# A change to a kernel

A Trainium2 kernel in raw Bass. Each change is traced through the code before it is run; then its result is given, and at the end why.

## The inputs

From the reference program:

~~~python
kernel_name = 'mk_xattn_seq_d2_seqx_r2_f949a3'
~~~

The reference program's inputs, by name, type and shape:

~~~text
x: float32 [8, 100, 640]
ctx_2048: float32 [8, 722, 1024]
fside_S_0: float32 [100]
L0_xattn_Wq: float32 [640, 640]
L0_xattn_Wk: float32 [640, 1024]
L0_xattn_Wv: float32 [640, 1024]
L0_xattn_Wk_ip: float32 [640, 1024]
L0_xattn_Wv_ip: float32 [640, 1024]
L0_xattn_Wo: float32 [640, 640]
L0_xattn_bo: float32 [640]
L1_xattn_Wq: float32 [640, 640]
L1_xattn_Wk: float32 [1024, 640]
L1_xattn_Wv: float32 [1024, 640]
L1_xattn_Wk_ip: float32 [1024, 640]
L1_xattn_Wv_ip: float32 [1024, 640]
L1_xattn_Wout: float32 [640, 640]
L1_xattn_bout: float32 [640]
~~~

## The kernel

This version passes the check below. Parts that the changes do not touch are left out, as marked.

~~~python
from contextlib import ExitStack
import concourse.bass as bass
import numpy as np
from concourse import mybir
ALU = mybir.AluOpType
ACT = mybir.ActivationFunctionType
AX = mybir.AxisListType
F32 = mybir.dt.float32
F16 = mybir.dt.float16
BF16 = mybir.dt.bfloat16
I32 = mybir.dt.int32
P = 128
B, S, C, CC = 8, 100, 640, 1024
TOK = 722
H, D = 20, 32
TEXT = 77
IP = TOK - TEXT
LAYERS = 2
HG = P // D
G = H // HG
KT = CC // P
CT = C // P
# ... lines 23 to 25 left out
TW = ODDS + B * TEXT
TT = 5
# ... lines 28 to 36 left out
VS = 2 * D + 2
PW = Q4 + 32
MT = B * S // 2
STEPS = B * G
QK = KT // 4
QW = QK * C
CH = KT * IP // 2
CB = 10400
# ... lines 45 to 59 left out
def xattn_pair_kernel(nc, ctx_d, text_d, x_d, w_d, wq_d, wo_d, bias_d, mask_d, const_d, sel_d, kd, qd, vd, cd, out_d):
    with ExitStack() as stack:
        def sb(name, shape, dt):
            return stack.enter_context(nc.sbuf_tensor(name, shape, dt))
        def psum(name, shape, dt=F32):
            return stack.enter_context(nc.psum_tensor(name, shape, dt))
        def sem(name):
            return stack.enter_context(nc.semaphore(name))
        w_hl = sb("w_hl", [P, 2, 2, KT, C], F16)
        cbuf = sb("cbuf", [P, 2, CB], F16)
        raw = sb("raw", [P, KT * TW], F32)
        t_hl = sb("t_hl", [P, 2, KT, TW], F16)
        qo = sb("qo", [P, CT, B * S], F32)
        extra = sb("extra", [P, CT * MT], F32)
        def c_part(b, m):
            return cbuf[:, b, m * KT * IP:(m + 1) * KT * IP].rearrange("p (k t) -> p k t", k=KT)
        ctx_raw = raw[:, 0:KT * IP].rearrange("p (k t) -> p k t", k=KT)
        text_raw = raw[:, :].rearrange("p (k t) -> p k t", k=KT)
# ... lines 78 to 87 stand in the diff
                 QPW, G * TEXT]
        ends = [int(e) for e in np.cumsum([0] + sizes)]
        text_w = 2 * 2 * KT * C // 2
        kt_w, vt_w = B * IPO, G * HG * VS // 2
        arena = sb("arena", [P, max(ends[-1], text_w + 2 * kt_w + 2 * vt_w)], F32)
        vst, prob, acc, khl, odd_sc, pp, qhl, kp, qp, kthl = (arena[:, a:b] for a, b in zip(ends, ends[1:]))
        vst = vst.bitcast(F16).rearrange("p (b t h v) -> p b t h v", b=2, t=NT + 1, h=HG)
        prob = prob.rearrange("p (r q) -> p r q", r=3)
        acc = acc[0:S].rearrange("s (b h d) -> s b h d", b=2, h=HG)
# ... lines 97 to 108 left out
        semq = [raw[0:S, n * IP:(n + 1) * IP] for n in range(2)]
        ti = raw[:, 2 * IP:3 * IP]
        sem_lo = [raw[0:S, 3 * IP + n * SW // 2:3 * IP + (n + 1) * SW // 2].bitcast(F16) for n in range(2)]
        junk = raw[0:S, 3 * IP + SW:3 * IP + SW + (IP + 1) // 2].bitcast(BF16)[:, 0:IP]
# ... lines 113 to 119 left out
        bias = sb("bias", [P, LAYERS, CT], F32)
        mask = sb("mask", [S, LAYERS], F32)
# ... lines 122 to 137 left out
        qs = sb("qs", [P, 6], F32)
        qparts = sb("qparts", [P, 2 * CT], F32)
        oinv = sb("oinv", [P, 1], F32)
        odd_both = sb("odd_both", [P, C], F32)
        odd_v, odd_in = odd_both[0:ODDS], odd_both
        rs = sb("rs", [P, 2, 8], F32)
        sm = sb("sm", [S, 4], F32)
        proj = psum("proj", [P, 2, 512])
        bankA, bankB = proj[:, 0, :], proj[:, 1, :]
        banks = (bankA, bankB)
        rows = psum("rows", [P, 2, 512])
        rows_h = rows[:, 0, :].bitcast(F16)
        rows_f = rows[:, :, :].rearrange("p b c -> p (b c)")
# ... lines 151 to 157 stand in the diff
        w_in = [sem(f"w_in{n}") for n in range(8)]
        w_parts, w_chain, w_high, w_low = sem("w_parts"), sem("w_chain"), sem("w_high"), sem("w_low")
        ctx_in, ctx_parts, ctx_chain, ctx_high, ctx_scaled = ((sem("ctx_in0"), sem("ctx_in1")), sem("ctx_parts"), sem("ctx_chain"),
                                                              sem("ctx_high"), sem("ctx_scaled"))
        ctx_low = (sem("ctx_low_even"), sem("ctx_low_odd"))
        c_out, c_load = (sem("c_out0"), sem("c_out1")), (sem("c_load0"), sem("c_load1"))
        bank_full, bank_free = (sem("bank_full0"), sem("bank_full1")), (sem("bank_free0"), sem("bank_free1"))
        kt_high, kt_low, kt_out = sem("kt_high"), sem("kt_low"), (sem("kt_out0"), sem("kt_out1"))
        vt_high, vt_low, vt_out = sem("vt_high"), sem("vt_low"), (sem("vt_out0"), sem("vt_out1"))
        tile_pads, odd_unit_ok, odd_at, odd_scaled, odd_placed = (sem("tile_pads"), sem("odd_unit_ok"), sem("odd_at"),
                                                                  sem("odd_scaled"), sem("odd_placed"))
        q_parts, q_chain, q_hi_ok, q_lo_ok, qw_out = (sem("q_parts"), sem("q_chain"), sem("q_hi_ok"), sem("q_lo_ok"),
                                                      sem("qw_out"))
        qp_in, kp_in, vt_in = ((sem(f"{n}0"), sem(f"{n}1")) for n in ("qp_in", "kp_in", "vt_in"))
        kthl_in = sem("kthl_in")
        row_full, row_free = sem("row_full"), sem("row_free")
        k_full, k_high, k_low, kw_out = sem("k_full"), sem("k_high"), sem("k_low"), sem("kw_out")
        v_full, v_high, v_low = sem("v_full"), sem("v_high"), sem("v_low")
        units_ok, scale_steps, row_scale, back_ok, zeroed, pads = (sem("units_ok"), sem("scale_steps"), sem("row_scale"),
                                                                   sem("back_ok"), sem("zeroed"), sem("pads"))
        probs, semq_ok, sem_ok, mxh_ok = sem("probs"), sem("semq_ok"), sem("sem_ok"), sem("mxh_ok")
        sem_chain, unit_ok = sem("sem_chain"), sem("unit_ok")
        sem_turned, s_sum = sem("sem_turned"), sem("s_sum")
        s_full, p_high, p_low = sem("s_full"), sem("p_high"), (sem("p_low_dve"), sem("p_low_pool"))
        pv_tile, pv_read, norm, o_sum = sem("pv_tile"), sem("pv_read"), sem("norm"), sem("o_sum")
        y_out = sem("y_out")
# ... lines 184 to 204 left out
        for l in range(LAYERS):
# ... lines 206 to 211 left out
            first_use += [("vt", l, t, c) for t in range(TT) for c in range(2)] + [("odd", l, 0, c) for c in range(2)]
        first_use += [("out", LAYERS - 1, half, c) for half in range(2) for c in range(CT)]
# ... lines 214 to 218 left out
        def bank_filled(eng, *name):
            n = USE[name]
            eng.wait_ge(bank_full[n % 2], n // 2 + 1)
            return banks[n % 2], bank_free[n % 2]
        def bank_done(eng, *name):
            n = USE[name]
            eng.wait_ge(bank_free[n % 2], n // 2 + 1)
        row_names = []
# ... lines 227 to 233 stand in the diff
                for g in range(G):
                    u = l * STEPS + i * G + g
                    ahead = l and i < B - 1
                    row_names += [("ctx", i + 1)] if l == 0 and g == 1 and i < B - 1 else []
                    row_names += [(("logit", "pT", "semq")[g - 2], i + 1)] if ahead and g >= 2 else []
                    row_names += [("oT", u - 1)] if u % STEPS else []
                    row_names += [("ti", i + 1)] if ahead and g == 3 else []
                    row_names += [("semT", i + 1)] if ahead and g == 4 else []
                    if u + 1 < (l + 1) * STEPS:
                        row_names += [("max", u + 1, h) for h in range(HG)] + [("shift", u + 1)]
        row_names.append(("oT", LAYERS * STEPS - 1))
        ROW = {name: n for n, name in enumerate(row_names)}
# ... lines 246 to 259 left out
        block = stack.enter_context(nc.Block())
        @block.sync
        def _(sp):
# ... lines 263 to 295 left out
            def load_half(r, h):
                if r:
                    split_done(sp, r - 1)
                sp.dma_start(raw[:, h * CH:(h + 1) * CH], ctx_d[r][:, h * CH:(h + 1) * CH]).then_inc(ctx_in[h], 16)
            def store_half(r, m):
                split_done(sp, r)
                a, b = 2 * m * CH, 2 * (m + 1) * CH
                sp.dma_start(cd[r][:, a:b], cbuf[:, r % 2, a:b]).then_inc(c_out[r % 2], 16)
            def fetch_half(i, m):
                a, b = 2 * m * CH, 2 * (m + 1) * CH
                sp.wait_ge(c_out[i % 2], placed(i, 32))
                sp.wait_ge(v_full, 2 * (LAYERS - 1) * STEPS + 2 * G * (i - 1))
                sp.dma_start(cbuf[:, i % 2, a:b], cd[i][:, a:b]).then_inc(c_load[i % 2], 16)
            def bulk(l, i, g):
                if l == 0:
# ... lines 311 to 318 left out
                    if g == 1 and i == 1:
                        sp.dma_start(x_first, x_d[0]).then_inc(x_in[0], 16)
                    if g == 2 and i == B - 2:
                        split_done(sp, B - 1)
                        sp.dma_start(wo[0], wo_d[0]).then_inc(wo_in, 16)
                    if g == 3 and i == B - 2:
                        sp.dma_start(x_raw, x_d[1]).then_inc(x_in[1], 16)
                    if g == 2 and i == B - 1:
                        sp.wait_ge(c_out[0], 32 * B // 2)
                        sp.dma_start(wq, wq_d[1]).then_inc(wq_in, 16)
                else:
                    if g == 4 and i < B - 2:
                        fetch_half(i + 2, 0)
                    if g == 0 and 0 < i < B - 1:
                        fetch_half(i + 1, 1)
# ... lines 334 to 343 stand in the diff
                sp.wait_ge(s, KT // 2)
            for h in range(2):
                load_half(0, h)
            for l in range(LAYERS):
                for g in range(G):
                    sp.wait_ge(kt_low, 2 * (G * l + g) + 2)
                    for m in range(2):
                        sp.dma_start(kd[:, g, :, m, 0:IPO].rearrange("b p t -> p b t"),
                                     kt[g % 2][:, m]).then_inc(kt_out[g % 2], 16)
                for t in range(TT):
                    n = min(P, B * TEXT - t * P)
                    sp.wait_ge(vt_low, 2 * (TT * l + t) + 2)
# ... lines 356 to 386 left out
            for half in range(2):
                for c in range(CT):
                    bank_done(sp, "out", 1, half, c)
                    sp.dma_start(out_d[half][:, c], xq[1][half][:, c, :]).then_inc(y_out, 16)
            sp.wait_ge(y_out, 16 * 2 * CT)
        @block.tensor
        def _(pe):
            def linear(weight, src, *name):
# ... lines 395 to 406 stand in the diff
                    else:
                        pe.wait_ge(x_in[half], 16)
                linear(wq, xq[l][half], "q", l, half, c)
            def out_tile(l, half, c):
                if c == 0:
                    row_done(pe, "oT", (l + 1) * STEPS - 1 - (0 if half else STEPS // 2))
                    if half == 0:
                        pe.wait_ge(wo_in, 16 * (l + 1))
                        pe.wait_ge(v_low, 2 * (l + 1) * STEPS)
                linear(wo[l], qo[:, :, half * MT:(half + 1) * MT], "out", l, half, c)
            def pairs(out, x, w, ks=range(KT), each_k=None):
                for k in ks:
                    if each_k:
                        each_k(k)
                    for m, (a, b) in enumerate(((0, 0), (0, 1), (1, 0))):
                        mm = nc.tensor.matmul(out, x[a](k), w[b](k), start=(k == 0 and m == 0),
                                              stop=(k == KT - 1 and m == 2))
                return mm
# ... lines 425 to 432 left out
            def turn(src, chain, n, *name):
                pe.wait_ge(chain, n)
                row_ready(pe, *name)
                nc.tensor.transpose(rows[:, 0, 0:P], src[:, 0:1].to_broadcast([P, P]), ident).then_inc(row_full, 1)
            def weight_turn(l, m):
                turn(ws, w_chain, 5 * (4 * l + m) + 1, "w", l, m)
            def kt_unit(l, g):
                if g == 0:
                    pe.wait_ge(w_low, 16 * l + 4)
                    if l == 0:
                        for s in t_low:
                            pe.wait_ge(s, KT // 2)
                for c in range(2):
                    bank, full = bank_ready(pe, "kt", l, g, c)
                    a = ODDS + c * 4 * TEXT
                    pairs(bank[:, 0:4 * TEXT], text_weights(0, g * P, (g + 1) * P), texts(a, a + 4 * TEXT)
                          ).then_inc(full, 1)
            def vt_unit(l, t):
                if t == 0:
                    pe.wait_ge(w_low, 16 * l + 8)
                for c in range(2):
                    bank, full = bank_ready(pe, "vt", l, t, c)
                    a = ODDS + t * P
                    b = min(a + P, TW)
                    pairs(bank[0:b - a, 0:C // 2], texts(a, b), text_weights(1, c * C // 2, (c + 1) * C // 2)
                          ).then_inc(full, 1)
            def odd_unit(l):
                pe.wait_ge(w_low, 16 * (l + 1))
                pe.wait_ge(k_low, 2 * l * STEPS + 4)
                for c in range(2):
                    bank, full = bank_ready(pe, "odd", l, 0, c)
                    pairs(bank[:, 0:C // 2], texts(0, P), ip_weights(1, c * C // 2, (c + 1) * C // 2)
                          ).then_inc(full, 1)
            def context_ready(r, k):
                if r < B:
                    pe.wait_ge(ctx_low[k % 2], r * (KT // 2) + k // 2 + 1)
                elif k == 0:
                    pe.wait_ge(c_load[r % 2], placed(r % B, 32))
            def k_part(n, c, half):
# ... lines 472 to 474 left out
                elif half == 0:
# ... lines 476 to 479 left out
                mm = pairs(banks[c][:, 0:w], ip_weights(0, g * P, (g + 1) * P), ips(r, a, a + w), ks, each)
                if half:
                    mm.then_inc(k_full, 1)
            def v_tile(n, t):
# ... lines 484 to 490 left out
                mm = pairs(banks[c][:, at:at + P], ips(r, a, a + P), ip_weights(1, g * P, (g + 1) * P))
                if t >= 4:
                    mm.then_inc(v_full, 1)
# ... lines 494 to 504 left out
            def max_turn(n):
                pe.wait_ge(mxh_ok, 2 * n + 2)
                row_ready(pe, "shift", n)
                for h in range(HG):
                    mm = nc.tensor.transpose(rows_h[:, h * S:(h + 1) * S], mxh[:, 4 * h:4 * h + P], ident16[0:S, 0:S])
                mm.then_inc(row_full, 1)
            def score_tile(u, j):
# ... lines 512 to 519 left out
                for h in range(HG):
                    mm = nc.tensor.matmul(st[:, j % 2, h * S:(h + 1) * S], kp[:, u % 2, h, a:b],
                                          qp[:, r % 2, q_col(g, h):q_col(g, h) + S], start=alone or h == 0,
                                          stop=alone)
                if not alone:
# ... lines 525 to 527 left out
                    for m, part in enumerate((sem_hi[:, r % 2], sem_lo[r % 2])):
                        mm = nc.tensor.matmul(st[:, j % 2, 0:Q4].rearrange("p (h q) -> p h q", h=HG), part[:, a:b],
                                              unit[:, r % 2].unsqueeze(1).to_broadcast([S, HG, S]),
                                              start=False, stop=m == 1)
                mm.then_inc(s_full, 1)
            def weigh(u, j):
# ... lines 534 to 539 left out
                for part, t in ((0, 0), (1, 1)) if j == 0 else ((1, j + 1),):
                    for h in range(HG):
                        for m, p in enumerate((p_hi, p_lo)):
                            mm = nc.tensor.matmul(pv[:, part, h * VS + m * D:(h + 1) * VS], p[:, j, h * S:h * S + P],
                                                  vst[:, u % 2, t, h, m * D:], start=(t < 2 and h == 0 and m == 0),
                                                  stop=(t in (0, NT) and h == HG - 1 and m == 1))
                mm.then_inc(pv_tile, 1)
# ... lines 547 to 551 left out
            def logits(i):
# ... lines 553 to 556 left out
                for g in range(G):
                    for m, (a, b) in enumerate(((0, 0), (0, 1), (1, 0))):
                        mm = nc.tensor.matmul(rows[:, 0, 0:TEXT], qhl[:, a, g * S:g * S + P], kthl[:, b, g, :],
                                              start=(g == 0 and m == 0), stop=(g == G - 1 and m == 2))
                mm.then_inc(row_full, 1)
# ... lines 562 to 565 left out
            def text_ip(i):
# ... lines 567 to 571 left out
                for c, at, (s, e) in ((0, IPO, (0, cut)), (1, 0, (cut, IP))):
                    mm = pairs(rows[0:b - a, c, at:at + e - s], texts(a, b), ips(B + i, s, e))
                mm.then_inc(row_full, 1)
            def semantic(i):
# ... lines 576 to 578 left out
                for c, at, (s, e) in ((0, IPO, (0, cut)), (1, 0, (cut, IP))):
                    mm = nc.tensor.matmul(rows[0:S, c, at:at + e - s], pT[:], ti[0:TEXT, s:e], start=True, stop=True)
                mm.then_inc(row_full, 1)
            def turn_semantic(i):
                pe.wait_ge(semq_ok, i + 1)
                row_ready(pe, "semT", i)
                for n, j in enumerate(ADDED):
                    a = ip_cols(j)[0] - IPO
                    mm = nc.tensor.transpose(rows[:, 0, n * S:(n + 1) * S], semq[i % 2][:, a:a + P], ident[0:S, 0:S])
                mm.then_inc(row_full, 1)
            def window(l, i, g):
# ... lines 590 to 595 left out
                else:
                    out_tile(l, 0, 2)
# ... lines 598 to 600 left out
                if l == 0 and g == 1 and i < B - 1:
                    turn(cs, ctx_chain, 5 * (i + 1) + 1, "ctx", i + 1)
# ... lines 603 to 609 left out
                else:
                    out_tile(l, 0, 3)
                score_tile(u, 2)
                if ahead and g == 2:
                    logits(i + 1)
                weigh(u, 0)
                if more:
                    v_tile(n, 4)
                score_tile(u, 3)
                if u % STEPS:
                    o_turn(u - 1)
# ... lines 621 to 627 stand in the diff
                if ahead and g == 4:
                    turn_semantic(i + 1)
                score_tile(u, 4)
                weigh(u, 2)
# ... lines 632 to 637 stand in the diff
                    k_part(k, 0, 0)
                else:
                    out_tile(l, 0, 0)
                weigh(u, 3)
                max_scores(n, 1)
                if more2:
                    k_part(k, 0, 1)
                weigh(u, 4)
                max_scores(n, 2)
                if more2:
                    k_part(k, 1, 0)
                else:
                    out_tile(l, 0, 1)
                weigh(u, 5)
                max_scores(n, 3)
                if more2:
                    k_part(k, 1, 1)
                max_turn(n)
            def first_step(l):
                u = l * STEPS
# ... lines 658 to 667 stand in the diff
            for c in range(CT):
                q_tile(0, 1, c)
            kt_unit(0, 0)
            weight_turn(0, 1)
            for g in range(1, G):
                kt_unit(0, g)
            weight_turn(0, 2)
            vt_unit(0, 0), vt_unit(0, 1)
            turn(cs, ctx_chain, 1, "ctx", 0)
            vt_unit(0, 2)
            turn(qs, q_chain, 1, "q", 0)
            vt_unit(0, 3), vt_unit(0, 4)
            for c in range(2):
                bank_done(pe, "vt", 0, TT - 1, c)
# ... lines 682 to 696 left out
            q_tile(1, 0, 0)
            o_turn(STEPS - 1)
            q_tile(1, 0, 1)
            weight_turn(1, 0)
            for c in range(2, CT):
                q_tile(1, 0, c)
            for c in range(CT):
                out_tile(0, 1, c)
# ... lines 705 to 717 stand in the diff
            for c in range(2):
                k_part(STEPS, c, 0), k_part(STEPS, c, 1)
            pe.wait_ge(pads, 2)
            logits(0)
            for c in range(2):
                k_part(STEPS + 1, c, 0), k_part(STEPS + 1, c, 1)
            odd_unit(1)
            for c in range(2):
# ... lines 726 to 737 left out
            for c in range(CT):
                out_tile(1, 1, c)
        @block.scalar
        def _(act):
            def load_quarter(l, m, q):
                if m >= 2:
                    act.wait_ge(w_low, 16 * l + (0, 0, 0, 8)[m] + q + 1)
                elif l:
# ... lines 746 to 749 left out
            def split_weight(l, m, qs=range(4)):
                act.wait_ge(w_chain, 5 * (4 * l + m) + 5)
                if m == 3:
                    act.wait_ge(w_low, 16 * l + 8)
                for q in qs:
                    a = q * QK
                    out = tw[:, 0, m] if m < 2 else w_hl[:, 0, m - 2]
                    nc.scalar.activation(out[:, a:a + QK, :].rearrange("p k c -> p (k c)"), slots[slot(m, q)], ACT.Copy,
                                         scale=wscale[:, ORDER[m]:ORDER[m] + 1]).then_inc(w_high, 1)
# ... lines 759 to 771 left out
            def fetch_context(i):
                act.wait_ge(c_out[i % 2], placed(i, 32))
                act.dma_start(cbuf[:, i % 2, 0:2 * KT * IP], cd[i]).then_inc(c_load[i % 2], 32)
            def q_tile(l, half, c):
                bank, free = bank_filled(act, "q", l, half, c)
                nc.scalar.activation(qo[:, c, half * MT:(half + 1) * MT], bank[:, 0:MT], ACT.Copy).then_inc(free, 1)
            def q_split(r):
                act.wait_ge(q_chain, 5 * (r // B) + 5)
                need(act, qw_out, 16 * r)
                if r > B:
                    row_done(act, "logit", r - B - 1)
                nc.scalar.activation(qhl[:, 0, 0:G * S].rearrange("p (g q) -> p g q", g=G), q_rows(r),
                                     ACT.Copy, scale=qs[:, 4:5]).then_inc(q_hi_ok, 1)
            def kt_unit(l, g):
                n = G * l + g
                if g < 2:
                    act.wait_ge(tile_pads, l + 1)
                for c in range(2):
                    bank, _ = bank_filled(act, "kt", l, g, c)
                    if c == 0 and g >= 2:
                        act.wait_ge(kt_out[g % 2], 32 * (3 if g % 2 == 0 else 2) * l + 32 * (g // 2))
                    nc.scalar.activation(kt[g % 2][:, 0, 4 * c:4 * c + 4, 0:TEXT],
                                         bank[:, 0:4 * TEXT].rearrange("p (b t) -> p b t", b=4), ACT.Copy,
                                         scale=VSC).then_inc(kt_high, 1)
            def vt_unit(l, t):
                n = min(P, B * TEXT - t * P)
                for c in range(2):
                    bank, _ = bank_filled(act, "vt", l, t, c)
                    if c == 0 and t >= 2:
                        act.wait_ge(vt_out[t % 2], 16 * (3 if t % 2 == 0 else 2) * l + 16 * (t // 2))
                    nc.scalar.activation(vt[t % 2][0:n, c * H // 2:(c + 1) * H // 2, D:2 * D],
                                         bank[0:n, 0:C // 2].rearrange("p (h d) -> p h d", d=D), ACT.Copy,
                                         scale=VSC).then_inc(vt_high, 1)
            def odd_unit(l):
                act.wait_ge(odd_unit_ok, l + 1)
                need(act, odd_at, 16 * l * B)
                for c in range(2):
                    bank, free = bank_filled(act, "odd", l, 0, c)
                    nc.scalar.activation(odd_v[:, c * C // 2:(c + 1) * C // 2], bank[0:ODDS, 0:C // 2], ACT.Copy,
# ... lines 811 to 863 left out
            def window(l, i, g):
# ... lines 865 to 895 left out
                exps(u, 4)
                if l and i < B - 1 and g == 4:
                    semantic(i + 1)
                if more:
                    v_unit(n, 1)
                exps(u, 5)
                split()
                if g == 1 and i < B - 1:
# ... lines 904 to 910 stand in the diff
            split_weight(0, 0)
            q_tile(0, 0, 4)
            q_tile(0, 1, 0)
            act.wait_ge(t_chain, 5)
            for k in range(4):
                split_text(k)
            q_tile(0, 1, 1)
            load_weight(0, 2)
            for k in range(4, KT):
                split_text(k)
            for c in range(2, CT):
                q_tile(0, 1, c)
            kt_unit(0, 0), kt_unit(0, 1)
            split_weight(0, 1, (0, 1))
            kt_unit(0, 2)
            split_weight(0, 1, (2, 3))
            kt_unit(0, 3), kt_unit(0, 4)
            vt_unit(0, 0)
            split_weight(0, 2, (0, 1))
            vt_unit(0, 1)
            split_weight(0, 2, (2, 3))
            load_weight(0, 3)
            act.wait_ge(ctx_chain, 5)
            vt_unit(0, 2)
            for k in SLICES[0:4]:
                split_context(0, k)
            vt_unit(0, 3)
            for k in SLICES[4:8]:
                split_context(0, k)
            vt_unit(0, 4)
            for h in range(2):
                split_done(act, 0)
                act.dma_start(raw[:, h * CH:(h + 1) * CH], ctx_d[1][:, h * CH:(h + 1) * CH]).then_inc(ctx_in[h], 16)
            for c in range(2):
                bank_done(act, "vt", 0, TT - 1, c)
            q_split(0)
# ... lines 947 to 949 left out
            split_weight(0, 3)
# ... lines 951 to 959 left out
            q_tile(1, 0, 0)
            o_turn(STEPS - 1)
            q_tile(1, 0, 1)
            row_filled(act, "oT", STEPS - 1)
            split_weight(1, 0)
            load_weight(1, 2)
            for c in range(2, CT):
                q_tile(1, 0, c)
            split_weight(1, 1)
# ... lines 969 to 986 stand in the diff
            logits(0)
            k_unit(STEPS + 1, 0), k_unit(STEPS + 1, 1)
            odd_unit(1)
            act.wait_ge(pads, 2)
            v_unit(STEPS, 0), v_unit(STEPS, 1)
            semantic(0)
            turn_semantic(0)
            for i in range(B):
# ... lines 995 to 998 left out
        def _(pool):
# ... lines 1000 to 1036 left out
            def scale_odd(r):
                pool.wait_ge(odd_at, 16 * (r + 1))
                pool.wait_ge(row_scale, r + 1)
                nc.gpsimd.tensor_tensor(odd_sc, odd_in[:], rs[:, r % 2, 6:7].to_broadcast([P, C]),
                                        ALU.mult).then_inc(odd_scaled, 1)
            def put_odd(n):
# ... lines 1043 to 1046 left out
                src = odd_sc[:, g * P:(g + 1) * P].rearrange("p (h d) -> p h d", h=HG)
                nc.gpsimd.tensor_copy(out[:, :, D:2 * D], src).then_inc(odd_placed, 1)
                pool.wait_ge(odd_placed, 2 * n + 1)
                nc.gpsimd.tensor_tensor(out[:, :, 0:D], src, out[:, :, D:2 * D], ALU.subtract).then_inc(odd_placed, 1)
# ... lines 1051 to 1095 left out
            for l in range(LAYERS):
# ... lines 1097 to 1112 left out
        def _(dve):
# ... lines 1114 to 1131 left out
            def weight_max(l, m):
                dve.wait_ge(w_parts, 16 * l + 4 * m + 4)
                if l or m:
                    dve.wait_ge(w_chain, 5 * (4 * l + m))
                nc.vector.tensor_reduce(ws[:, 0:1], wparts[:, m % 2], AX.X, ALU.max).then_inc(w_chain, 1)
# ... lines 1137 to 1148 left out
            def weight_parts(l, m, qs):
                for q in qs:
                    weight_part(l, 4 * m + q)
            def weight_lows(l, m, qs):
                for q in qs:
                    weight_low(l, 4 * m + q)
# ... lines 1155 to 1169 left out
            def context_scale(r):
                turned_max(cs, "ctx", r)
# ... lines 1172 to 1176 left out
            def kt_unit(l, g):
                for c in range(2):
                    n = 2 * (G * l + g) + c
                    dve.wait_ge(kt_high, n + 1)
                    bank, free = bank_filled(dve, "kt", l, g, c)
                    nc.vector.scalar_tensor_tensor(kt[g % 2][:, 1, 4 * c:4 * c + 4, 0:TEXT],
                                                   bank[:, 0:4 * TEXT].rearrange("p (b t) -> p b t", b=4), VSC,
                                                   kt[g % 2][:, 0, 4 * c:4 * c + 4, 0:TEXT], ALU.mult,
                                                   ALU.subtract).then_inc(free, 1)
                    bank_done(dve, "kt", l, g, c)
                    nc.vector.memset(sm[:, 3:4], 0.0).then_inc(kt_low, 1)
            def vt_unit(l, t):
                n = min(P, B * TEXT - t * P)
                for c in range(2):
                    dve.wait_ge(vt_high, 2 * (TT * l + t) + c + 1)
                    bank, free = bank_filled(dve, "vt", l, t, c)
                    lo, hi = (vt[t % 2][0:n, c * H // 2:(c + 1) * H // 2, m * D:(m + 1) * D] for m in range(2))
                    nc.vector.scalar_tensor_tensor(lo, bank[0:n, 0:C // 2].rearrange("p (h d) -> p h d", d=D), VSC, hi,
                                                   ALU.mult, ALU.subtract).then_inc(free, 1)
                    bank_done(dve, "vt", l, t, c)
                    nc.vector.memset(sm[:, 3:4], 0.0).then_inc(vt_low, 1)
            def out_tile(l, half, c):
                bank, free = bank_filled(dve, "out", l, half, c)
                x = xq[1][half]
                if l == 0:
                    dve.wait_ge(x_in[half], 32)
                nc.vector.scalar_tensor_tensor(x[:, c, :], bank[:, 0:MT], bias[:, l, c:c + 1], x[:, c, :],
                                               ALU.add, ALU.add).then_inc(free, 1)
            def q_part(l, half, c):
                bank_done(dve, "q", l, half, c)
                n = CT * half + c
                nc.vector.tensor_reduce(qparts[:, n:n + 1], qo[:, c, half * MT:(half + 1) * MT], AX.X, ALU.max,
                                        apply_absolute_value=True).then_inc(q_parts, 1)
            def q_max(l):
                dve.wait_ge(q_parts, 2 * CT * (l + 1))
                nc.vector.tensor_reduce(qs[:, 0:1], qparts[:], AX.X, ALU.max).then_inc(q_chain, 1)
            def q_scale(l):
                turned_max(qs, "q", l)
                scale_chain(qs, q_chain, 5 * l, qs[:, 4:5], qs[:, 5:6], TOPQ)
            def q_split(r):
                dve.wait_ge(q_hi_ok, r + 1)
                nc.vector.scalar_tensor_tensor(qhl[:, 1, 0:G * S].rearrange("p (g q) -> p g q", g=G), q_rows(r),
                                               qs[:, 4:5], qhl[:, 0, 0:G * S].rearrange("p (g q) -> p g q", g=G),
                                               ALU.mult, ALU.subtract).then_inc(q_lo_ok, 1)
            def layer_scale(l):
                dve.wait_ge(w_chain, 20 * (l + 1))
                dve.wait_ge(q_chain, 5 * (l + 1))
                nc.vector.tensor_scalar(wrow[:, 0:2], winv[:, 0:2], qs[:, 5:6], SC / VSC, ALU.mult,
# ... lines 1225 to 1254 left out
            def v_unit(n, c):
                dve.wait_ge(v_high, 2 * n + (c + 1))
                if c == 0:
                    low, high = (vst[:, n % 2, 2:6, :, m * D:(m + 1) * D].rearrange("p t h d -> p (t h) d")
                                 for m in range(2))
                    src = bankA
                else:
                    low, high = (vst[:, n % 2, 6, :, m * D:(m + 1) * D] for m in range(2))
                    src = bankB[:, 0:P]
                nc.vector.scalar_tensor_tensor(low, src.rearrange("p (n d) -> p n d", d=D), VSC, high,
# ... lines 1265 to 1368 left out
            def window(l, i, g):
# ... lines 1370 to 1418 left out
                else:
                    out_tile(l, 0, 2)
                if ahead and g == 3:
                    text_ip(i + 1)
                add_semantic(u, 4)
                add_semantic(u, 5)
                if ahead and g == 4:
                    semantic_low(i + 1)
                low()
                prob_low(u, 4)
                if more:
# ... lines 1430 to 1436 stand in the diff
                    maxima(n, 1)
                    if more2:
                        k_unit(k, 0)
                    else:
                        out_tile(l, 0, 0)
                    maxima(n, 2)
                    context_work(1)
                    maxima(n, 3)
                    shift_parts(n)
                    if not more2:
                        out_tile(l, 0, 1)
# ... lines 1448 to 1450 left out
                if g == 1 and i < B - 1:
                    q_split(r + 1)
# ... lines 1453 to 1461 left out
            weight_parts(0, 0, range(4))
            weight_max(0, 0)
# ... lines 1464 to 1468 left out
            weight_lows(0, 0, range(4))
# ... lines 1470 to 1473 left out
            weight_parts(0, 1, range(4))
            weight_max(0, 1)
            for c in range(CT):
                q_part(0, 0, c)
            kt_unit(0, 0)
            weight_scale(0, 1)
            kt_unit(0, 1)
            weight_lows(0, 1, (0, 1))
            weight_parts(0, 2, (0, 1))
            kt_unit(0, 2)
            weight_lows(0, 1, (2, 3))
            weight_parts(0, 2, (2, 3))
            kt_unit(0, 3)
            weight_max(0, 2)
# ... lines 1488 to 1490 left out
            kt_unit(0, 4)
# ... lines 1492 to 1494 left out
            vt_unit(0, 0)
            weight_lows(0, 2, (0, 1))
# ... lines 1497 to 1499 left out
            vt_unit(0, 1)
            context_scale(0)
            weight_lows(0, 2, (2, 3))
            vt_unit(0, 2)
            q_scale(0)
            context_low(0, 0), context_low(0, 2)
            vt_unit(0, 3)
            context_low(0, 4), context_low(0, 6)
            weight_parts(0, 3, (0, 1))
            vt_unit(0, 4)
            weight_parts(0, 3, (2, 3))
            weight_max(0, 3)
            q_split(0)
            k_unit(0, 0), k_unit(0, 1)
            weight_scale(0, 3)
            weight_lows(0, 3, range(4))
# ... lines 1516 to 1524 left out
            weight_parts(1, 0, range(4))
            weight_max(1, 0)
            weight_scale(1, 0)
            weight_lows(1, 0, range(4))
            weight_parts(1, 1, range(4))
            weight_max(1, 1)
            for c in range(CT):
                q_part(1, 0, c)
            for c in range(CT):
# ... lines 1534 to 1558 stand in the diff
            k_unit(STEPS + 1, 0), k_unit(STEPS + 1, 1)
            text_probs(0)
            probs_put(0)
            text_ip(0)
            v_unit(STEPS, 0), v_unit(STEPS, 1)
            semantic(0)
            semantic_scale(0)
            semantic_low(0)
            first_step(1)
            for i in range(B):
# ... lines 1569 to 1574 stand in the diff
           L0_xattn_Wo, L0_xattn_bo, L1_xattn_Wq, L1_xattn_Wk, L1_xattn_Wv, L1_xattn_Wk_ip, L1_xattn_Wv_ip,
           L1_xattn_Wout, L1_xattn_bout):
    import concourse.bacc as bacc
    from concourse.bass_utils import run_bass_kernel_spmd
# ... lines 1579 to 1584 stand in the diff
    text = ctx[:, :, :, 0:TEXT].transpose(1, 2, 0, 3).reshape(P, KT, B * TEXT)
    xs = np.asarray(x).reshape(2, MT, CT, P).transpose(0, 3, 2, 1)
    weights = [np.asarray(w).T for w in (L0_xattn_Wk, L0_xattn_Wk_ip, L0_xattn_Wv, L0_xattn_Wv_ip)]
    weights += [np.asarray(w) for w in (L1_xattn_Wk, L1_xattn_Wk_ip, L1_xattn_Wv, L1_xattn_Wv_ip)]
    sel = np.zeros((P - IPO, 2 * HG, KW), np.float16)
    sel[0, :, 0:TEXT], sel[1, :, 0:TEXT] = -SHIFT, -1.0
    sel[2, :, IPO:], sel[3, :, IPO:] = -SHIFT, -1.0
    arrays = {
        "ctx": ip.reshape(B, P, KT * IP),
# ... lines 1594 to 1601 stand in the diff
        "sel": sel.reshape(P - IPO, 2 * HG * KW),
    }
    arrays = {f"{n}_dram": np.ascontiguousarray(a) for n, a in arrays.items()}
    nc = bacc.Bacc("TRN2", target_bir_lowering=False, num_devices=1)
    ins = [nc.dram_tensor(n, a.shape, mybir.dt.from_np(a.dtype), kind="ExternalInput").ap() for n, a in arrays.items()]
    kd = nc.dram_tensor("k_dram", (B, G, P, 2, KW), F16, kind="Internal").ap()
    qd = nc.dram_tensor("q_dram", (2, P, 2, G * S), F16, kind="Internal").ap()
    vd = nc.dram_tensor("v_dram", (B * TEXT, H, VS), F16, kind="Internal").ap()
    cd = nc.dram_tensor("c_dram", (B, P, 2 * KT * IP), F16, kind="Internal").ap()
    out = nc.dram_tensor("out_dram", (2, P, CT, MT), F32, kind="ExternalOutput").ap()
    xattn_pair_kernel(nc, *ins, kd, qd, vd, cd, out)
    got = run_bass_kernel_spmd(nc, [arrays], core_ids=[0]).results[0]["out_dram"]
    return got.transpose(0, 3, 2, 1).reshape(B, S, C)
~~~

## The check

Each version is built for the chip and then run in the instruction-level simulator with its race detector on. The run must end, and the outputs must be finite and agree with the reference within bounds. A version can fail by a data race, a semaphore race, a deadlock, NaN or inf, wrong values, a read of memory that it has not written, or a refusal by the build. The simulator fills memory that was never written with NaN and refuses most reads of bytes that still belong to an earlier tile.

## Change 1, to the kernel above

~~~diff
--- before.py
+++ after.py
@@ -78,10 +78,10 @@
         slots = [cbuf[:, 1, 2 * n * QW:2 * (n + 1) * QW].bitcast(F32) for n in range(4)]
         halves = [w_hl[:, m, 1].rearrange("p k c -> p (k c)").bitcast(F32) for m in range(2)]
         slots += [halves[n // 2][:, n % 2 * QW:(n % 2 + 1) * QW] for n in range(4)]
-        wq = cbuf[:, 0, 0:2 * CT * C].bitcast(F32).rearrange("p (k n) -> p k n", k=CT)
+        wq = cbuf[:, 0, 0:2 * CT * C].bitcast(F32).rearrange("p (c k n) -> p c k n", c=CT, k=CT)
         x_late = cbuf[:, 0, 2 * CT * C:2 * CT * (C + MT)].bitcast(F32).rearrange("p (c t) -> p c t", c=CT)
         x_first = extra[:, :].rearrange("p (c t) -> p c t", c=CT)
-        wo = (raw[:, 0:CT * C].rearrange("p (k n) -> p k n", k=CT), wq)
+        wo = (raw[:, 0:CT * C].rearrange("p (c k n) -> p c k n", c=CT, k=CT), wq)
         x_raw = raw[:, CT * C:CT * (C + MT)].rearrange("p (c t) -> p c t", c=CT)
         xq = ((x_first, x_late), (x_first, x_raw))
         sizes = [2 * (NT + 1) * HG * VS // 2, 3 * Q4, 2 * HG * D, IP + 1, C, NT * PW, QHW, HG * KW,
@@ -151,7 +151,7 @@
         st = psum("st", [P, 2, 512])
         pv = psum("pv", [P, 2, 512])
         const_in, ready, sel_in = sem("const_in"), sem("ready"), sem("sel_in")
-        x_in, wq_in, wo_in = (sem("x_in0"), sem("x_in1")), sem("wq_in"), sem("wo_in")
+        x_in, wq_first, wq_in, wo_in = (sem("x_in0"), sem("x_in1")), sem("wq_first"), sem("wq_in"), sem("wo_in")
         text_in, t_parts, t_chain, t_high, t_scaled = (sem("text_in"), sem("t_parts"), sem("t_chain"), sem("t_high"),
                                                        sem("t_scaled"))
         t_low = (sem("t_low_even"), sem("t_low_odd"))
@@ -227,7 +227,7 @@
         for l in range(LAYERS):
             row_names += [("oT", STEPS - 1)] if l else []
             row_names += [("w", l, 0)] + ([] if l else [("text",)]) + [("w", l, 1), ("w", l, 2)]
-            row_names += [("w", l, 3), ("q", l)] if l else [("ctx", 0), ("q", l), ("w", l, 3)]
+            row_names += [("q", l), ("w", l, 3)] if l else [("ctx", 0), ("q", l), ("w", l, 3)]
             row_names += [(n, 0) for n in ("logit", "pT", "ti", "semq", "semT")] if l else []
             row_names += [("max", l * STEPS, h) for h in range(HG)] + [("shift", l * STEPS)]
             for i in range(B):
@@ -334,10 +334,10 @@
                     if g == 4 and i == B - 2:
                         sp.wait_ge(v_full, 2 * (LAYERS * STEPS - G))
                         sp.dma_start(wo[1], wo_d[1]).then_inc(wo_in, 16)
+            sp.dma_start(x_first, x_d[0]).then_inc(x_in[0], 16)
             sp.dma_start(const[:], const_d).then_inc(const_in, 16)
             sp.dma_start(bias[:], bias_d).then_inc(const_in, 16)
             sp.dma_start(mask[:], mask_d).then_inc(const_in, 16)
-            sp.dma_start(x_first, x_d[0]).then_inc(x_in[0], 16)
             sp.dma_start(raw[:], text_d).then_inc(text_in, 16)
             sp.dma_start(x_late, x_d[1]).then_inc(x_in[1], 16)
             for s in t_low:
@@ -395,12 +395,15 @@
                 _, _, half, c = name
                 bank, full = bank_ready(pe, *name)
                 for k in range(CT):
-                    mm = nc.tensor.matmul(bank[:, 0:MT], weight[:, k, c * P:(c + 1) * P], src[:, k],
+                    mm = nc.tensor.matmul(bank[:, 0:MT], weight[:, c, k], src[:, k],
                                           start=(k == 0), stop=(k == CT - 1))
                 mm.then_inc(full, 1)
             def q_tile(l, half, c):
+                if l == 0:
+                    pe.wait_ge(wq_in if c else wq_first, 16)
+                elif c == 0:
+                    pe.wait_ge(wq_in, 32)
                 if c == 0:
-                    pe.wait_ge(wq_in, 16 * (l + 1))
                     if l:
                         for t in range(CT):
                             bank_done(pe, "out", 0, half, t)
@@ -621,7 +624,7 @@
                 weigh(u, 1)
                 if more:
                     v_tile(n, 5)
-                else:
+                elif l == 0:
                     out_tile(l, 0, 4)
                 if ahead and g == 3:
                     text_ip(i + 1)
@@ -632,6 +635,8 @@
                 score_tile(u, 5)
                 if not more:
                     weigh(u, 3), weigh(u, 4), weigh(u, 5)
+                    if l:
+                        out_tile(l, 0, 4)
                     return
                 max_scores(n, 0)
                 if more2:
@@ -658,10 +663,10 @@
                 for h in range(HG):
                     max_scores(u, h)
                 max_turn(u)
+            for c in range(4):
+                q_tile(0, 0, c)
             pe.wait_ge(const_in, 48)
             pe.wait_ge(ready, 2)
-            for c in range(4):
-                q_tile(0, 0, c)
             weight_turn(0, 0)
             q_tile(0, 0, 4)
             turn(ts, t_chain, 1, "text")
@@ -705,13 +710,13 @@
             weight_turn(1, 1)
             for c in range(CT):
                 q_tile(1, 1, c)
+            kt_unit(1, 0)
             weight_turn(1, 2)
-            kt_unit(1, 0), kt_unit(1, 1), kt_unit(1, 2)
+            kt_unit(1, 1), kt_unit(1, 2), kt_unit(1, 3)
+            turn(qs, q_chain, 6, "q", 1)
+            kt_unit(1, 4), vt_unit(1, 0), vt_unit(1, 1)
             weight_turn(1, 3)
-            kt_unit(1, 3), kt_unit(1, 4)
-            turn(qs, q_chain, 6, "q", 1)
-            for t in range(TT):
-                vt_unit(1, t)
+            vt_unit(1, 2), vt_unit(1, 3), vt_unit(1, 4)
             for c in range(2):
                 bank_done(pe, "vt", 1, TT - 1, c)
             pe.wait_ge(w_low, 28)
@@ -904,7 +909,8 @@
                     q_split(r + 1)
                 if more2:
                     k_unit(k, 0)
-            act.dma_start(wq, wq_d[0]).then_inc(wq_in, 16)
+            act.dma_start(wq[:, 0], wq_d[0][:, 0]).then_inc(wq_first, 16)
+            act.dma_start(wq[:, 1:], wq_d[0][:, 1:]).then_inc(wq_in, 16)
             load_weight(0, 0), load_weight(0, 1)
             for c in range(4):
                 q_tile(0, 0, c)
@@ -969,18 +975,23 @@
             for c in range(CT):
                 q_tile(1, 1, c)
             fetch_context(0)
-            split_weight(1, 2)
+            kt_unit(1, 0), kt_unit(1, 1)
+            split_weight(1, 2, (0, 1))
+            kt_unit(1, 2)
+            split_weight(1, 2, (2, 3))
             load_weight(1, 3)
-            kt_unit(1, 0), kt_unit(1, 1), kt_unit(1, 2)
-            split_weight(1, 3)
+            kt_unit(1, 3), kt_unit(1, 4)
+            vt_unit(1, 0), vt_unit(1, 1)
+            split_weight(1, 3, (0, 1))
+            vt_unit(1, 2)
+            split_weight(1, 3, (2, 3))
+            vt_unit(1, 3)
+            q_split(B)
             act.wait_ge(w_low, 32)
             fetch_context(1)
-            kt_unit(1, 3), kt_unit(1, 4)
-            for t in range(TT):
-                vt_unit(1, t)
+            vt_unit(1, 4)
             for c in range(2):
                 bank_done(act, "vt", 1, TT - 1, c)
-            q_split(B)
             act.wait_ge(kt_out[0], 192)
             act.wait_ge(vt_out[0], 96)
             k_unit(STEPS, 0), k_unit(STEPS, 1)
@@ -1430,7 +1441,8 @@
                     v_unit(n, 1)
                 else:
                     out_tile(l, 0, 3)
-                    out_tile(l, 0, 4)
+                    if l == 0:
+                        out_tile(l, 0, 4)
                 if more:
                     maxima(n, 0)
                     context_work(1)
@@ -1534,25 +1546,33 @@
                 out_tile(0, 1, c)
             weight_scale(1, 1)
             weight_lows(1, 1, range(4))
-            weight_parts(1, 2, range(4))
-            weight_max(1, 2)
             for c in range(CT):
                 q_part(1, 1, c)
             q_max(1)
+            weight_parts(1, 2, range(4))
+            weight_max(1, 2)
+            kt_unit(1, 0)
             weight_scale(1, 2)
-            weight_lows(1, 2, range(4))
-            kt_unit(1, 0)
-            weight_parts(1, 3, range(4))
+            kt_unit(1, 1)
+            weight_lows(1, 2, (0, 1))
+            kt_unit(1, 2)
+            weight_lows(1, 2, (2, 3))
+            kt_unit(1, 3)
+            q_scale(1)
+            weight_parts(1, 3, (0, 1))
+            kt_unit(1, 4)
+            weight_parts(1, 3, (2, 3))
+            vt_unit(1, 0)
             weight_max(1, 3)
-            kt_unit(1, 1), kt_unit(1, 2)
             weight_scale(1, 3)
-            weight_lows(1, 3, range(4))
-            kt_unit(1, 3), kt_unit(1, 4)
-            q_scale(1)
+            vt_unit(1, 1)
+            weight_lows(1, 3, (0, 1))
+            vt_unit(1, 2)
+            weight_lows(1, 3, (2, 3))
+            vt_unit(1, 3)
             layer_scale(1)
-            for t in range(TT):
-                vt_unit(1, t)
             q_split(B)
+            vt_unit(1, 4)
             new_scale(B)
             k_unit(STEPS, 0), k_unit(STEPS, 1)
             logits(0)
@@ -1569,6 +1589,7 @@
                 for g in range(G):
                     window(1, i, g)
             normalise(2 * STEPS - 1)
+            out_tile(1, 0, 4)
             for c in range(CT):
                 out_tile(1, 1, c)
 def kernel(x, ctx_2048, fside_S_0, L0_xattn_Wq, L0_xattn_Wk, L0_xattn_Wv, L0_xattn_Wk_ip, L0_xattn_Wv_ip,
@@ -1579,6 +1600,8 @@
     def rows_first(w):
         w = np.asarray(w)
         return w.reshape(-1, P, w.shape[1]).transpose(1, 0, 2).reshape(P, -1)
+    def by_tile(w):
+        return np.asarray(w).reshape(CT, P, CT, P).transpose(1, 2, 0, 3)
     ctx = np.asarray(ctx_2048).transpose(0, 2, 1).reshape(B, KT, P, TOK).transpose(0, 2, 1, 3)
     ip = ctx[:, :, :, TEXT:]
     odd = ip[:, :, :, 0:ODD].transpose(1, 2, 0, 3).reshape(P, KT, ODDS)
@@ -1594,8 +1617,8 @@
         "text": np.concatenate([odd, text], axis=2).reshape(P, KT * TW),
         "x": xs,
         "w": np.stack([rows_first(w) for w in weights]),
-        "wq": np.stack([rows_first(np.asarray(L0_xattn_Wq).T), rows_first(L1_xattn_Wq)]).reshape(LAYERS, P, CT, C),
-        "wo": np.stack([rows_first(np.asarray(L0_xattn_Wo).T), rows_first(L1_xattn_Wout)]).reshape(LAYERS, P, CT, C),
+        "wq": np.stack([by_tile(np.asarray(L0_xattn_Wq).T), by_tile(L1_xattn_Wq)]),
+        "wo": np.stack([by_tile(np.asarray(L0_xattn_Wo).T), by_tile(L1_xattn_Wout)]),
         "bias": np.stack([np.asarray(b).reshape(CT, P).T for b in (L0_xattn_bo, L1_xattn_bout)], axis=1),
         "mask": np.stack([np.ones(S, np.float32), np.asarray(fside_S_0)], axis=1),
         "const": np.eye(P, dtype=np.float32),
~~~

### Trace

1. Hunks in order.
   - `wq`, `wo`: same words, now viewed as `[P, c, k, n]`.
   - Semaphore `wq_first` is new.
   - `row_names`: for l=1, `("q", 1)` now precedes `("w", 1, 3)`.
   - SP: the `x_first` load moves ahead of `const`, `bias`, `mask`.
   - `linear` takes `weight[:, c, k]`; `q_tile` waits on `wq_first`/`wq_in`.
   - PE, last window of l=1: `out_tile(1,0,4)` moves behind `weigh(u,5)`.
   - PE start: four q tiles move ahead of `const_in` and `ready`.
   - PE, ACT and DVE, layer 1 prologue: kt/vt units interleaved with the weight splits. ACT and DVE run `q_split(B)` before `vt_unit(1,4)`.
   - ACT: the `wq` load is cut into two DMAs.
   - DVE: `out_tile(1,0,4)` follows `normalise(2 * STEPS - 1)`.
   - Host: `by_tile` replaces `rows_first` for `wq` and `wo`.

2. Shapes and values. `by_tile` reshapes 640×640 to (k, p, c, n) and transposes to (p, c, k, n), stacked to (2,128,5,5,128). The SBUF view holds 5·5·128 = 3200 words, equal to `CT*C`. `weight[:, c, k]` is rows k·128+p, columns c·128+n, exactly the old `weight[:, k, c*P:(c+1)*P]`. Both `wq` and `wo` are converted on both sides, so the values agree.

3. Semaphores of `wq`. c=0 waits `wq_first` 16, which one DMA alone raises. c=1..4 wait `wq_in` 16, raised only by the `wq[:, 1:]` DMA until SP's layer 1 load late in layer 0, behind `c_out[0]`. Layer 1 waits 32 = 16+16. Half 1 of layer 0 finds both already met. Each DMA contributes its full 16, and SP's layer 1 load is issued only after PE's layer 0 waits on `wq_in` have passed, so no partial count can be mistaken.

4. Early q tiles. They read `wq` and `x_first` and write a proj bank. `const` (the identity) is not an operand. The x load carries `x_in[0]` 16 and never waited for `ready`. `weight_turn(0,0)` still follows both waits. `const_in` still reaches 48 through its three DMAs.

5. Row order for l=1. PE issues w0, w1, w2, q, w3, which is the new list. DVE consumes `weight_scale(1,2)`, `q_scale(1)`, `weight_scale(1,3)` in that order. `turn(qs, q_chain, 6, ...)` needs `q_max(1)`, which DVE runs before all of these.

6. Is there a cycle in the prologue? PE kt(1,0) needs `w_low` 20, from the lows of m=1... more exactly 16+4, the lows of (1,0), done earlier. DVE: `weight_max(1,2)` gives `w_chain` 31, then kt(1,0), for which ACT already issues kt(1,0). PE `weight_turn(1,2)` comes after its kt(1,0), so `weight_scale(1,2)` is fed. ACT kt(1,1) runs ahead of split (1,2), which waits 35. `load_weight(1,3)` waits `w_low` 25..28; the DVE lows of (1,2) end before kt(1,3), while the ACT splits feeding them precede the load. DVE parts of (1,3) then get their data. `weight_turn(1,3)` waits 36, raised after DVE vt(1,0); PE has issued vt(1,0) and vt(1,1) by then. Split (1,3) waits 40, raised before DVE vt(1,1). No cycle in the printed lines; the Pool side of `tile_pads` is left out.

7. Tail. PE out(1,0,4) needs the bank freed by out(1,0,2), which DVE does in the window. DVE normalises after PE has issued weigh 5, then reads out(1,0,4), then out(1,1,c). The bank order 0,1,2,3,4 then half 1 stays that of `first_use`. Layer 0 keeps its old position on both engines.

8. Slot reuse. `fetch_context(1)` overwrites `cbuf[:, 1]`, the slots of m=3, and still waits `w_low` 32. `fetch_context(0)` still follows the layer 1 q tiles.

9. `q_split(B)` writes `qhl`, which lies in `arena`. Does it lie over live text weights? `arena` is sized `max(ends[-1], text_w + 2 * kt_w + 2 * vt_w)`, so text weights and attention buffers share it. `text_w` = 2·2·8·640/2 = 10240 words. Sizes before `qhl`:
   - `vst`: `v_unit` uses tiles 2:6 and 6, so NT+1 = 7, giving 2·7·4·66/2 = 1848;
   - `prob` 3·400 = 1200;
   - `acc` 256;
   - `khl` 646;
   - `odd_sc` 640;
   - `pp` 6·432 = 2592.
   
   The sum is 7182, taking Q4 = HG·S = 400. So `qhl` starts at word 7182, inside the 10240.

10. Which weights are those? `tw[:, 0, m]` puts the high/low index first, and each piece is 8·640/2 = 2560 words. With `tw` at word 0 (its line is left out, but `text_w + ...` fits that), high m=0 is 0–2560, high m=1 is 2560–5120, low m=0 is 5120–7680 and low m=1 is 7680–10240. The high half of `qhl` holds 500 f16 = 250 words, 7182–7432, over the low key weights. ACT writes it after its kt(1,4) and vt(1,3) banks were filled, so PE has finished all kt reads. That half is ordered.

11. The low half, written by DVE. `logits` reads `qhl[:, a, g * S:g * S + P]` to column 528, so each half is at least 528 f16 = 264 words. The low half starts at 7446 or later and its 250 written words end at 7696 or later. Words 7680–7696 are the low value weights m=1, k=0, columns 0–31. PE `vt_unit(1,4)` with c=0 reads them: `text_weights(1, 0, 320)` with b=1, the second matmul of k=0.

12. What orders that read against the DVE write? DVE runs `vt_unit(1,3)`, `layer_scale(1)`, `q_split(B)`, then `vt_unit(1,4)`. `q_split` waits only `q_hi_ok`, B+1. ACT raises it after vt(1,3), `q_chain` and `qw_out`, all of which can be met with PE vt(1,4) not finished. The first wait proving PE past vt(1,4,0) is `bank_filled(dve, "vt", 1, 4, 0)`, now after the write. Formerly ACT's `bank_done(act, "vt", 1, TT - 1, c)` for both c came before its `q_split(B)`, and DVE had run all vt units. Layer 0 still keeps that order. The engines are unsynchronised except by semaphores, as the Trainium skill's "The Big Picture" states, so this write-after-read has no order.

13. PE may in practice have read k=0 already, so the values could survive. A detector going by order still sees two unordered accesses to the same bytes. The lines for `tw`, `qhl` and QHW are left out, so the overlap rests on the reconstructed offsets.

14. Weighing: views, counts, row order, banks and the tail close. The moved `q_split(B)` loses the wait guarding the text weights in `arena`; its low half reaches about 16 words or more into weights still read by vt(1,4). A data race is the expected first failure, the left-out layout being the main doubt.

Verdict before the run: it fails with a data race (chance of passing: 32 in 100).

### Result

The version failed with a data race.

~~~text
RaceCondition: Single-core race (core 0)
WRITE(arena) without proper synchronization with prior op READ(arena) which is PE instruction #11571, but this WRITE is only synchronized with PE instructions through #11569.
Prior Instruction I-14163 :  PE Matmult out=[dt.float32@proj_set:[[1024, 104], [1, 320]]] in=[dt.float16@arena_set+15360:[[26192, 128], [1, 320]], dt.float16@t_hl_set+552:[[10496, 128], [1, 104]]] start_tensor_calc=False stop_tensor_calc=False tile_size=(128, 128) tile_position=(0, 0) 
Current Instruction I-34735 : DVE TensorScalarPtr wait:S[q_hi_ok]>=9 out=[dt.float16@arena_set+14896:[[26192, 128], [1, 500]]] in=[dt.float32@qo_set:[[4000, 128], [800, 5], [1, 100]], dt.float32@qs_set+4:[[6, 128], [1, 1]], dt.float16@arena_set+14364:[[26192, 128], [1, 500]]] op0=AluOpType.mult reverse0=False op1=AluOpType.subtract reverse1=False apply_transpose=False is_tensor_scalar_addr=False is_scalar_tensor_tensor=True is_tensor_tensor_scan=False negate_second_output=False  update:S[q_lo_ok]++1
~~~

## Trying a fix

Step 12 found it. DVE I-34735, waiting only q_hi_ok>=9, writes 500 elements from arena 14896; PE I-14163 reads 320 from 15360, so 36 overlap. PE #11571 exceeds the synchronized #11569. DVE's `q_split(B)` must follow `vt_unit(1, 4)`; ACT's earlier half, from 14364, ends before 15360.

~~~diff
--- before.py
+++ after.py
@@ -1572,6 +1572,6 @@
             vt_unit(1, 3)
             layer_scale(1)
+            vt_unit(1, 4)
             q_split(B)
-            vt_unit(1, 4)
             new_scale(B)
             k_unit(STEPS, 0), k_unit(STEPS, 1)
~~~

DVE now passes both `bank_filled` waits of `vt_unit(1, 4)` before it writes the low half, so PE's last text-weight reads come first. ACT raises `q_hi_ok` and then serves `vt_unit(1, 4)` without needing `q_lo_ok`; its `w_low` 32 comes from DVE lows issued earlier, so no printed cycle arises. Counts and space do not change. The run had already reached this point, and the moved `out_tile(1, 0, 4)` and left-out Pool waits remain the main doubts. Chance of passing: 88 in 100.

The patched version passed the check.

The pass confirms that DVE's `vt_unit(1, 4)` in front of `q_split(B)` supplies the order; the patched version was not run on a chip. It cures the fault and gives up only DVE's early low split; ACT's early high split stays. "DVE's `q_split(B)` must follow `vt_unit(1, 4)`" is too strong: a wait for the bank filled by PE's vt(1,4), c=0, ahead of the split would also order the overlapping read.

## Why change 1 failed

The deciding rule comes from the message and from the Trainium skill's "The Big Picture": engines run in parallel and only semaphores order them. Before the change, both `bank_done` waits on ACT and all of DVE's vt units preceded the query split. A chip can be harmed, since PE could read query bits as weights. No chip was tried, so how often this would happen is unknown.

The trace in hindsight. The verdict before the run was right, and by the real cause; step 12 decided it.

One statement in step 12 is false: "The first wait proving PE past vt(1,4,0) is `bank_filled(dve, "vt", 1, 4, 0)`". The earlier `dve.wait_ge(vt_high, ...)`, at 2·9+0+1 = 19, already proves it through ACT. Both come after the write in the failing version, so the finding stands.

Steps 9 to 11 rested on the left-out `tw`, `qhl` and QHW lines. The message confirms word 7182 (14364/2) and word 7680 (15360/2). It puts the low half at word 7448, ending at 7698, so columns 0–35 overlap; the 0–31 of step 11 was only the lower bound.

The pass of the patched version settles the doubt about a cycle in step 6 for the simulator.

To carry over. When a write into an aliased arena is moved, or a wait that stood ahead of it is, compute both byte ranges and find which wait ahead of the write still proves the other engine's last read of the bytes that overlap.
